# A change to a kernel

A Trainium2 kernel in raw Bass. Each change is traced through the code before it is run; then its result is given, and at the end why.

## The inputs

From the reference program:

~~~python
kernel_name = 'mk_early_fusion_d2_tok_img512_r4_8cd5a3'
~~~

The reference program's inputs, by name, type and shape:

~~~text
x: float32 [16, 112, 112, 3]
txt: float32 [16, 77, 128]
L0_tok_conv_w: float32 [16, 16, 15, 128]
L0_tok_conv_b: float32 [128]
L0_tok_gamma: float32 [128]
L0_tok_beta: float32 [128]
L0_tok_dense_w: float32 [128, 128]
L0_tok_dense_b: float32 [128]
L0_attn_in_proj_w: float32 [384, 128]
L0_attn_in_proj_b: float32 [384]
L0_attn_out_proj_w: float32 [128, 128]
L0_attn_out_proj_b: float32 [128]
L0_attn_t: float32 [8]
L0_ffn_Wr: float32 [128, 4]
L0_ffn_br: float32 [4]
L0_ffn_Wgate: float32 [4, 128, 4]
L0_ffn_bgate: float32 [4, 4]
L0_ffn_W1: float32 [16, 128, 512]
L0_ffn_W3: float32 [16, 128, 512]
L0_ffn_W2: float32 [16, 512, 128]
L1_attn_Wx0: float32 [128, 1280]
L1_attn_Wh0: float32 [256, 1280]
L1_attn_b0: float32 [1280]
L1_attn_Wx1: float32 [256, 1280]
L1_attn_Wh1: float32 [256, 1280]
L1_attn_b1: float32 [1280]
L1_attn_Wfc: float32 [256, 128]
L1_attn_bfc: float32 [128]
L1_ffn_W1: float32 [8, 128, 256]
L1_ffn_b1: float32 [8, 256]
L1_ffn_W2: float32 [8, 256, 128]
L1_ffn_b2: float32 [8, 128]
L1_ffn_Wg: float32 [128, 8]
L1_ffn_bg: float32 [8]
~~~

## The kernel

This version passes the check below. Parts that the changes do not touch are left out, as marked.

~~~python
import math
from contextlib import ExitStack
import concourse.bass as bass
from concourse import mybir
F32 = mybir.dt.float32
F32R = mybir.dt.float32r
BF16 = mybir.dt.bfloat16
F16 = mybir.dt.float16
I32 = mybir.dt.int32
ALU = mybir.AluOpType
ACT = mybir.ActivationFunctionType
AX = mybir.AxisListType.X
P = 128
BATCH, SIDE, COLORS = 16, 112, 3
# ... lines 15 to 19 left out
SEQ = PATCHES + WORDS
TOKENS = SEQ * BATCH
NBLK = 4
BLK = TOKENS // NBLK
TILES = TOKENS // SEQ
D = 128
# ... lines 26 to 40 left out
KH = RH // P
# ... lines 42 to 49 left out
H_SCALE = 1024.0
W_SCALE = 64.0
ROUND = 4
LAG = 3
HID_SCALE = 4.0
# ... lines 55 to 63 left out
NT1 = (TOKENS + E1 * (P - 1)) // P
XR = XW2 // 2 + 8
F_ROW = 2 * F0
X1_LOADS = (0, 1, 3, 7, 12, 17, NT1)
CONV_B, GAMMA, BETA, DENSE_B, OUT_B, FC_B, QKV_B = 0, 1, 2, 3, 4, 5, 6
FB1 = QKV_B + 6
NCOLS = FB1 + E1 * C1
C_ID, C_DIST, C_SEL = 0, P, P + SEQ
# ... lines 72 to 77 left out
def build(nc, taps_in, patches_in, txt_in, cols_in, const_in, dense_in, qkvw_in, outw_in, heads_in, w0_in,
# ... lines 79 to 83 left out
    with ExitStack() as ctx:
# ... lines 85 to 94 left out
        def sg(name):
            if name not in sems:
                sems[name] = ctx.enter_context(nc.semaphore(name))
            return sems[name]
# ... lines 99 to 105 left out
        bank = [b[:, :] for b in low_banks] + [quad[:, i, :] for i in range(4)]
        stream = sb("stream", [P, TOKENS])
        xn = sb("xn", [P, TOKENS])
        mean_mat = sb("mean_mat", [P, P])
        cols = sb("cols", [P, NCOLS])
        const = sb("const", [P, NCONST])
        eps = sb("eps", [P, 3])
        half_mean = sb("half_mean", [P, 2, 32])
        spread_row = sb("spread_row", [P, 2, P])
        warm = sb("warm", [P, 1])
        one = sb("one", [P, 1])
        ident = const[:, C_ID:C_ID + P]
# ... lines 118 to 128 left out
            def view(words, parts=P):
                a = over[0:parts, at[0]:at[0] + words]
                at[0] += words
                assert at[0] <= end, (at[0], end)
                return a
            return view, at
        view, at = region(0)
        sq = view(NBLK * BLK).rearrange("p (u n) -> p u n", u=NBLK)
# ... lines 137 to 144 left out
        view, at = region(LOADED)
# ... lines 146 to 148 left out
        view, at = region(STAGE + 2 * W0, LOADED)
# ... lines 150 to 160 left out
        view, at = region(STAGE)
# ... lines 162 to 188 left out
        view, at = region(REC_AT + 4 * W0, X16_AT)
        tile_hot = view(COMBOS * NT // 2, SEQ).bitcast(F16).rearrange("p (c n) -> p c n", c=COMBOS)
        view, at = region(PAIR_AT)
# ... lines 192 to 194 left out
        view, at = region(PAIR_AT)
# ... lines 196 to 205 left out
        view, at = region(0, POST, post)
        hist = view(KH * TOKENS).rearrange("p (t n) -> p t n", t=SEQ)
# ... lines 208 to 221 left out
        fc_w = view(KH * D).rearrange("p (k n) -> p k n", k=KH)
# ... lines 223 to 225 left out
        view, at = region(Y_AT, POST, post)
        y_all = view(COMBOS * D, SEQ).rearrange("p (t k d) -> p t k d", k=PICKS, t=TILES)
        mixed = view(TILES * D, SEQ).rearrange("p (t d) -> p t d", t=TILES)
        view, at = region(X16_AT)
        f_raw = view(E1 * F0).rearrange("p (e n) -> p e n", e=E1)
        b2 = view(E1 * F_ROW // 2, 1).bitcast(F16).rearrange("p (e s d) -> p e s d", e=E1, s=F_ROW // D)
# ... lines 232 to 237 stand in the diff
        xrow16 = xrow.rearrange("p t n -> p (t n)").bitcast(F16).rearrange("p (t n) -> p t n", t=TILES)
        xs = view(NT1 * XR).rearrange("p (t n) -> p t n", t=NT1)
        xs16 = xs.rearrange("p t n -> p (t n)").bitcast(F16).rearrange("p (t n) -> p t n", t=NT1)
        ID = D
        PADS = NT1
# ... lines 243 to 245 left out
        view, at = region(REC_AT)
        fc_sb = view(2 * BLK).rearrange("p (u n) -> p u n", u=2)
# ... lines 248 to 256 left out
        expert1_at = view(2 * NT1, 1).bitcast(I32).rearrange("p (a i) -> p a i", a=2)
# ... lines 258 to 260 left out
        y1_sb = view(NT1 * D).rearrange("p (i d) -> p i d", i=NT1)
        assert at[0] <= X16_AT
        view, at = region(0, POST, post)
# ... lines 264 to 269 left out
        def col(i):
            return cols[:, i:i + 1]
        def blk(t, j):
            return t[:, j * BLK:(j + 1) * BLK]
# ... lines 274 to 278 left out
        AGAIN = {"tok": 0, "ln1": 0, "ln2": 0, "ln3": 0, "ln4": 1}
        STAGES = {"tok": 1, "ln1": 2, "ln2": 3, "ln3": 4, "ln4": 5}
        NORM = {"tok": 0, "ln1": 2, "ln2": 2 + NBLK, "ln3": 2 + 2 * NBLK, "ln4": 2 + 3 * NBLK}
        def normed(eng, tag, blocks=NBLK):
            eng.wait_ge(sg("normed"), NORM[tag] + AGAIN[tag] + blocks)
        def norm_pe(pe, tag, src, banks, wait, between=lambda: None):
            n = len(src)
            for j in range(n):
                wait(pe, j)
                pe.matmul(banks[j][:, 0:src[j].shape[1]], mean_mat[:, :], src[j], start=True, stop=True
                          ).then_inc(sg("mean"), 1)
            pe.wait_ge(sg("spread_row"), SPREAD_ROWS)
            for j in range(n):
                variance_of(pe, tag, j, src[j].shape[1] // 2, banks[n])
            between()
            pe.wait_ge(sg("inverted"), STAGES[tag] + AGAIN[tag])
            for j in range(n):
                scale_of(pe, j, src[j].shape[1] // 2, banks[j])
        def variance_of(pe, tag, j, width, out):
            pe.wait_ge(sg("squared"), NORM[tag] + j + 1)
            for h in range(2):
                ins = pe.matmul(out[32 * j:32 * j + 32, 0:width], half_mean[:, h, :],
                                sq[:, j, h * width:(h + 1) * width], start=h == 0, stop=h == 1)
            ins.then_inc(sg("variance"), 1)
        def scale_of(pe, j, width, out):
            part = slice(32 * j, 32 * j + 32)
            for h in range(2):
                ins = pe.matmul(out[:, h * width:(h + 1) * width], spread_row[part, h, :],
                                sq[part, 0, 0:width], start=True, stop=True)
            ins.then_inc(sg("scale_ps"), 1)
        def norm_act(act, tag, dst, banks, e, between=lambda: None):
            n = len(dst)
            act.wait_ge(sg("filled"), 5)
            act.activation(warm[:, :], warm[:, :], ACT.Sqrt)
            for j in range(n):
                act.wait_ge(sg("centred"), NORM[tag] + j + 1)
                act.activation(sq[:, j, 0:dst[j].shape[1]], dst[j], ACT.Square).then_inc(sg("squared"), 1)
            between()
            act.wait_ge(sg("variance"), NORM[tag] + n)
            width = dst[0].shape[1] // 2
            act.activation(sq[0:32 * n, 0, 0:width], banks[n][0:32 * n, 0:width], ACT.Sqrt,
                           bias=eps[0:32 * n, e:e + 1]).then_inc(sg("deviation"), 1)
        def norm_dve(dve, tag, src, dst, banks, between=lambda: None, ahead=lambda: None):
            n = len(dst)
            for j in range(n):
                dve.wait_ge(sg("mean"), NORM[tag] + j + 1)
                dve.tensor_tensor(dst[j], src[j], banks[j][:, 0:src[j].shape[1]], ALU.subtract
                                  ).then_inc(sg("centred"), 1)
            ahead()
            dve.wait_ge(sg("deviation"), STAGES[tag])
            width = dst[0].shape[1] // 2
            dve.reciprocal(sq[0:32 * n, 0, 0:width], sq[0:32 * n, 0, 0:width]).then_inc(sg("inverted"), 1)
            between()
            for j in range(n):
                dve.wait_ge(sg("scale_ps"), NORM[tag] + AGAIN[tag] + j + 1)
                dve.tensor_tensor(dst[j], dst[j], banks[j][:, 0:src[j].shape[1]], ALU.mult).then_inc(sg("normed"), 1)
        xn_blocks = [blk(xn, j) for j in range(NBLK)]
        st_blocks = [blk(stream, j) for j in range(NBLK)]
        conv_blocks = [conv[:, j * EBLK:(j + 1) * EBLK] for j in range(2)]
        emb_blocks = [emb[:, j * EBLK:(j + 1) * EBLK] for j in range(2)]
        PARTS = (slice(0, RCH // 2), slice(RCH // 2, RCH))
# ... lines 340 to 359 left out
        def w_high(act, e):
# ... lines 361 to 363 left out
            act.activation(w_half(e, 0), w_raw(e), ACT.Copy, scale=W_SCALE).then_inc(sg("w_high"), 1)
            if e in LOW_POOL:
                act.activation(w_raw(e), w_raw(e), ACT.Copy, scale=W_SCALE).then_inc(sg("w_scaled"), 1)
        def w_low_pool(pool, e):
            pool.wait_ge(sg("w_scaled"), LOW_POOL.index(e) + 1)
            pool.tensor_tensor(w_half(e, 1), w_raw(e), w_half(e, 0), ALU.subtract).then_inc(sg("w_low"), 1)
        def w_low_dve(dve, e):
            dve.wait_ge(sg("w_high"), e + 1)
            dve.scalar_tensor_tensor(out=w_half(e, 1), in0=w_raw(e), scalar=W_SCALE, in1=w_half(e, 0),
                                     op0=ALU.mult, op1=ALU.subtract).then_inc(sg("w_low_dve"), 1)
# ... lines 374 to 387 left out
        def tok_pool(pool):
            pool.memset(mean_mat[:, :], 1.0 / D).then_inc(sg("filled"), 1)
            pool.memset(eps[:, 0:1], 1e-3).then_inc(sg("filled"), 1)
            pool.memset(eps[:, 1:2], 1e-5).then_inc(sg("filled"), 1)
# ... lines 392 to 396 left out
            pool.memset(warm[:, :], 0.0).then_inc(sg("filled"), 1)
            pool.memset(eps[:, 2:3], 1e-5 / H_SCALE ** 2).then_inc(sg("filled"), 1)
# ... lines 399 to 411 left out
        def tok_pe(pe):
# ... lines 413 to 424 left out
            norm_pe(pe, "tok", conv_blocks, bank[2:6], lambda e, j: e.wait_ge(sg("conv_sb"), j + 1))
# ... lines 426 to 436 left out
        def distance_bias(dve):
# ... lines 438 to 444 left out
            dve.reciprocal(slope[:, 3, :], slope[:, 2, :]).then_inc(sg("slope"), 1)
# ... lines 446 to 451 left out
        def tok_dve(dve):
# ... lines 453 to 467 left out
            dve.tensor_copy(const16[:, K_ID:K_ID + P], ident).then_inc(sg("const16"), 1)
# ... lines 469 to 581 left out
        def att_act(act):
# ... lines 583 to 586 left out
            def step(m, u):
# ... lines 588 to 592 left out
                if here(m, 3, BATCH + 2):
                    for a in range(2):
# ... lines 595 to 597 left out
                        act.activation(attT[:, a].rearrange("p j k -> p (j k)"), bank[2 + a][0:SEQ, 0:HALF * SEQ],
                                       ACT.Copy).then_inc(sg(f"turned{a}"), 1)
                if here(m, 0, BATCH - 1):
# ... lines 601 to 603 left out
                    for w in range(4):
                        ins = act.activation(qk[:, u % 2, w, :], bank[0][:, w * SEQ:(w + 1) * SEQ], ACT.Identity,
                                             bias=col(QKV_B + w))
# ... lines 607 to 617 left out
        def att_dve(dve):
            norm_dve(dve, "ln1", [st_blocks[j] for j in WORDS_FIRST], [xn_blocks[j] for j in WORDS_FIRST], bank)
            dve.wait_ge(sg("decay"), 1)
            def step(m, u):
# ... lines 622 to 637 left out
                if here(m, 2, BATCH + 1):
# ... lines 639 to 642 left out
                    dve.reciprocal(srec[:, v, :], ssum[:, v, :]).then_inc(sg("srec"), 1)
# ... lines 644 to 649 left out
            for j in range(NBLK):
                dve.wait_ge(sg("projected"), j + 1)
                dve.scalar_tensor_tensor(out=st_blocks[j], in0=bank[2 + j][:, 0:BLK], scalar=col(OUT_B),
                                         in1=st_blocks[j], op0=ALU.add, op1=ALU.add).then_inc(sg("attended"), 1)
# ... lines 654 to 666 left out
        HALF_BLK = BLK // 2
# ... lines 668 to 674 left out
        AFTER = {"taken": 1, "logit_shift": 2, "expert_f": 3, "place": 4, "expert_at": 5, "src_row": 6, "dst_row": 7,
# ... lines 676 to 689 left out
        def ffn_sp(sp):
# ... lines 691 to 706 left out
            for w in range(7):
                if w == 0:
                    sp.wait_ge(sg("inverted"), STAGES["ln2"])
                    sp.wait_ge(sg("scale_ps"), NORM["ln2"] + NBLK)
# ... lines 711 to 720 left out
        def ffn_pool(pool):
            for e in LOW_POOL[3:]:
                w_low_pool(pool, e)
            for c in range(COMBOS // 2):
                if c == 0:
                    pool.wait_ge(sg("route_dve"), AFTER["place"])
# ... lines 727 to 740 left out
            pool.wait_ge(sg("route_dve"), AFTER["src_row"])
            for i in range(LOOK):
                fetch(i)
            pool.wait_ge(sg("route_dve"), AFTER["dst_row"])
# ... lines 745 to 751 left out
        def ffn_pe(pe):
            norm_pe(pe, "ln2", st_blocks, bank, lambda e, j: e.wait_ge(sg("attended"), j + 1))
# ... lines 754 to 765 left out
            pe.wait_ge(sg("route_dve"), AFTER["taken"])
# ... lines 767 to 773 left out
            pe.wait_ge(sg("route_dve"), AFTER["expert_f"])
            pe.transpose(EXPERT[0:1, 0:SEQ], expert_f[:, 1:2], ident[0:SEQ, 0:SEQ]).then_inc(sg("route_pe"), 1)
# ... lines 776 to 790 left out
            def expert_of(i):
                return nc.values_load(expert_at[0:1, i:i + 1], engines=(mybir.EngineType.PE,), min_val=0,
                                      max_val=(E0 - 1) * 2 * W0,
                                      skip_runtime_bounds_check_because="expert_f is the minimum with the last expert")
# ... lines 795 to 816 left out
            pe.wait_ge(sg("route_dve"), AFTER["expert_at"])
            pe.wait_ge(sg("w_low"), len(LOW_POOL))
            pe.wait_ge(sg("w_low_dve"), len(LOW_DVE) - len(LATE))
            at_of = {0: expert_of(0)}
            for i in range(PE_AHEAD):
                turn(i)
            pe.wait_ge(sg("route_dve"), AFTER["dst_row"])
# ... lines 824 to 847 left out
            pe.wait_ge(sg("bias"), 1)
            for t in range(TILES):
# ... lines 850 to 857 left out
                if t >= QUARTER and t % QUARTER == 1:
                    centre_pe(j - 1, j).then_inc(sg("mean"), 1)
            centre_pe(NBLK - 1, NBLK, slice(0, HALF_BLK))
            centre_pe(NBLK - 1, NBLK + 1, slice(HALF_BLK, BLK)).then_inc(sg("mean"), 1)
            variance_of(pe, "ln3", NBLK - 2, HALF_BLK, LN3_ROWS)
            variance_of(pe, "ln3", NBLK - 1, HALF_BLK, LN3_ROWS)
            pe.wait_ge(sg("inverted"), STAGES["ln3"])
            pe.wait_ge(sg("centred"), LN3 + 1)
            pe.matmul(LN3_BANK[0][:, FIRST_COLS], spread_row[0:32, 0, :], sq[0:32, 0, FIRST_COLS], start=True, stop=True
                      ).then_inc(sg("scale_ps"), 1)
        def rest_of_scales(pe):
            pe.wait_ge(sg("inverted"), STAGES["ln3"] + 1)
            pe.wait_ge(sg("normed"), LN3 + 1)
            pe.matmul(LN3_BANK[0][:, FIRST.stop * BATCH:HALF_BLK], spread_row[0:32, 0, :],
                      sq[0:32, 0, FIRST.stop * BATCH:HALF_BLK], start=True, stop=True)
            pe.matmul(LN3_BANK[0][:, HALF_BLK:BLK], spread_row[0:32, 1, :], sq[0:32, 0, 0:HALF_BLK], start=True, stop=True
                      ).then_inc(sg("scale_ps"), 1)
            for j in range(1, NBLK):
                pe.wait_ge(sg("centred"), LN3 + j + 1)
                scale_of(pe, j, HALF_BLK, LN3_BANK[j])
        def ffn_act(act):
# ... lines 879 to 881 left out
            for j in range(NBLK):
                act.wait_ge(sg("rows_ps"), j + 1)
                act.activation(x16[:, j * QUARTER:(j + 1) * QUARTER, 0, :],
                               bank[ROWS_BANK[j]][0:SEQ, :].rearrange("p (t d) -> p t d", t=QUARTER), ACT.Copy,
                               scale=H_SCALE).then_inc(sg("x16_high"), 1)
            act.wait_ge(sg("route_dve"), AFTER["logit_shift"])
# ... lines 888 to 890 left out
            def turned(i):
# ... lines 892 to 894 left out
                act.activation(xT[:, i % 4, :], T_bank, ACT.Copy).then_inc(sg("xT"), 1)
            def high(i):
# ... lines 897 to 899 left out
                act.activation(hidT[:, i % 2, 0, :], hidT_bank[i % 2], ACT.Copy).then_inc(sg("hid_high"), 1)
# ... lines 901 to 923 left out
            def centred(j):
                act.wait_ge(sg("mean"), LN3 + j + 1)
                act.activation(sq[:, j, 0:BLK], LN3_BANK[j][:, 0:BLK], ACT.Square).then_inc(sg("squared"), 1)
                act.activation(xn_blocks[j], LN3_BANK[j][:, 0:BLK], ACT.Copy).then_inc(sg("centred"), 1)
# ... lines 928 to 939 left out
            act.wait_ge(sg("variance"), LN3 + NBLK)
            act.activation(sq[:, 0, 0:HALF_BLK], LN3_ROWS[:, 0:HALF_BLK], ACT.Sqrt, bias=eps[:, 2:3],
                           scale=1.0 / H_SCALE ** 2).then_inc(sg("deviation"), 1)
        def route(dve):
# ... lines 944 to 950 left out
            dve.wait_ge(sg("route_pe"), AFTER["logits"])
# ... lines 952 to 976 left out
            dve.tensor_tensor(by_expert(taken[:, 0:EW]), per_group(groups(second)[:, :, 0, :]),
                              groups(second)[:, :, 1:, :], ALU.mult).then_inc(sg("route_dve"), 1)
# ... lines 979 to 982 left out
            dve.tensor_tensor(prob, logit0, spread(top_p[:, 0, :]), ALU.subtract).then_inc(sg("route_dve"), 1)
            def rows_low(j):
                dve.wait_ge(sg("x16_high"), j + 1)
                dve.scalar_tensor_tensor(out=x16[:, j * QUARTER:(j + 1) * QUARTER, 1, :],
                                         in0=bank[ROWS_BANK[j]][0:SEQ, :].rearrange("p (t d) -> p t d", t=QUARTER),
                                         scalar=H_SCALE, in1=x16[:, j * QUARTER:(j + 1) * QUARTER, 0, :],
                                         op0=ALU.mult, op1=ALU.subtract).then_inc(sg("x16_low"), 1)
            def tiles(a):
                return tiles_of[:, a, 8:8 + E0]
            dve.wait_ge(sg("route_pe"), AFTER["prefix"])
# ... lines 993 to 1004 left out
            dve.tensor_scalar(expert_f[:, 1:2], expert_f[:, 0:1], float(E0 - 1), float(2 * W0), ALU.min, ALU.mult
                              ).then_inc(sg("route_dve"), 1)
# ... lines 1007 to 1014 left out
            dve.scalar_tensor_tensor(out=place[:, 2, :], in0=place[:, 1, :], scalar=-float(P), in1=place[:, 0, :],
                                     op0=ALU.mult, op1=ALU.add).then_inc(sg("route_dve"), 1)
            dve.wait_ge(sg("route_dve"), AFTER["place"])
# ... lines 1018 to 1026 left out
            dve.wait_ge(sg("route_pe"), AFTER["expert_ps"])
            dve.tensor_copy(expert_at, EXPERT[0:1, 0:NT]).then_inc(sg("route_dve"), 1)
# ... lines 1029 to 1035 left out
            dve.wait_ge(sg("route_pe"), AFTER["table"])
            link(dve, dve.tensor_reduce(src_f, TABLE[:, 0:PICKS * NT].rearrange("p (k i) -> p i k", k=PICKS), AX, ALU.add))
            dve.tensor_scalar(src_row, src_f, -1.0, 0.0, ALU.add, ALU.max).then_inc(sg("route_dve"), 1)
# ... lines 1039 to 1046 left out
            dve.scalar_tensor_tensor(out=dst_row, in0=row_f[:, 0:NT], scalar=-1.0, in1=src_f, op0=ALU.add, op1=ALU.add
                                     ).then_inc(sg("route_dve"), 1)
# ... lines 1049 to 1057 left out
            link(dve, dve.reciprocal(top_p[:, 1, :], top_p[:, 0, :]))
            link(dve, dve.tensor_tensor(pick, pick, spread(top_p[:, 1, :]), ALU.mult))
            picks = pick.rearrange("p (t i) k -> p t i k", t=TILES)
            link(dve, dve.tensor_scalar(picks[:, :, 0, :], picks[:, :, 0, :], 1.0 / (float(GROUPS) ** 0.5 * HID_SCALE * W_SCALE), None,
# ... lines 1062 to 1069 left out
        def ffn_dve(dve):
            norm_dve(dve, "ln2", st_blocks, xn_blocks, bank)
            route(dve)
            def low(i):
                dve.wait_ge(sg("hid_high"), i + 1)
                dve.tensor_tensor(hidT[:, i % 2, 1, :], hidT_bank[i % 2], hidT[:, i % 2, 0, :], ALU.subtract
# ... lines 1076 to 1082 left out
            for i in range(NT + 3):
                if i >= 3:
                    keep(i - 3)
                if i < NT:
# ... lines 1087 to 1090 left out
                    dve.scalar_tensor_tensor(out=hid[:, i % 2, :], in0=bank[2 + i % 2],
                                             scalar=HID_SCALE / (H_SCALE * W_SCALE), in1=silu[:, i % 2, :],
# ... lines 1093 to 1098 left out
                if w is not None:
                    dve.wait_ge(sg("rec_high"), w + 1)
                    for part, scale in REC_PARTS:
                        ins = dve.scalar_tensor_tensor(out=rec_w[:, w, 1, part], in0=rec_raw[:, part], scalar=scale,
                                                       in1=rec_w[:, w, 0, part], op0=ALU.mult, op1=ALU.subtract)
                    ins.then_inc(sg("rec_low"), 1)
            biases(dve)
            for g in range(TILES // 2):
# ... lines 1107 to 1119 left out
                if g >= 2 and g % 2 == 0:
                    j = g // 2 - 1
                    add_rows(dve, st_blocks[j], bank[MIX_BANK[j]][:, 0:BLK], j + 1)
            add_rows(dve, st_blocks[NBLK - 1][:, 0:HALF_BLK], bank[MIX_BANK[NBLK - 1]][:, 0:HALF_BLK], NBLK)
            add_rows(dve, st_blocks[NBLK - 1][:, HALF_BLK:BLK], bank[1][:, 0:HALF_BLK], NBLK + 1)
# ... lines 1125 to 1127 left out
        def biases(dve):
            dve.tensor_tensor(centre, ident, mean_mat[:, :], ALU.subtract).then_inc(sg("bias"), 1)
            dve.wait_ge(sg("recb_in"), 16)
            for s in range(3):
                link(dve, dve.tensor_copy(bias_cast[0:96, :, s, :], bias_raw[0:96]))
                if s < 2:
                    link(dve, dve.tensor_tensor(bias_raw[0:96], bias_raw[0:96], bias_cast[0:96, :, s, :], ALU.subtract))
            for s in range(3):
                dve.tensor_copy(bias_part[32 * s:32 * s + 32], bias_cast[32 * s:32 * s + 32, :, s, :])
            for step in range(PAIR):
                for part, scale in ((slice(0, 2 * KH), H_SCALE * W_SCALE / 2), (slice(2 * KH, GCH), H_SCALE * W_SCALE)):
                    ins = dve.tensor_scalar(
                        bias_sel[0:96, :].rearrange("p (m s b) -> p m s b", m=GCH, s=PAIR)[:, part, step, :],
                        const[0:96, C_SEL:C_SEL + GW].rearrange("p (m b) -> p m b", m=GCH)[:, part],
                        scale, None, ALU.mult)
# ... lines 1143 to 1149 stand in the diff
        def pair_banks(l, q):
            return bank[4 * l + 2 * q], bank[4 * l + 2 * q + 1]
        def wave(eng, both):
            for t in range(2 * BEHIND):
# ... lines 1154 to 1159 left out
        def rec_sp(sp):
            sp.wait_ge(sg("routed"), NBLK + 1)
            sp.dma_start(fc_w, fcw_in).then_inc(sg("fcw_in"), 16)
            sp.dma_start(b2_row, fb2_in.rearrange("(z e) d -> z e d", z=1)).then_inc(sg("fg_in"), 16)
            sp.dma_start(fg_w, fg_in).then_inc(sg("fg_in"), 16)
            sp.dma_start(fg_b, fgb_in.broadcast_to([SEQ, E1])).then_inc(sg("fg_in"), 16)
            for u in range(2):
                half = slice(u * E1 // 2, (u + 1) * E1 // 2)
                sp.dma_start(f_raw[:, half, :], f_in[half].rearrange("e p n -> p e n")).then_inc(sg("f_in"), 16)
        def rec_pool(pool):
            normed(pool, "ln3", 1)
            def load(t, q):
                if here(t, 2 * PAIR, SEQ):
                    pool.wait_ge(sg("pre_y0"), t - 3)
                if isinstance(t, int) and t in (FIRST.stop, FIRST.stop + PAIR):
                    normed(pool, "ln3", 2 if t == FIRST.stop else NBLK + 1)
# ... lines 1176 to 1180 left out
                pool.tensor_tensor(xcur_parts[:, q, :, 1, :], rows, xcur_parts[:, q, :, 0, :], ALU.subtract
                                   ).then_inc(sg("xcur"), PAIR)
            load(0, 0)
            def both(t, u):
                if u % PAIR == 0 and here(t, 0, SEQ - 4):
                    load(t + PAIR, 1 - u // PAIR)
                if here(t, BEHIND + 1, SEQ + BEHIND):
# ... lines 1188 to 1190 left out
                    pool.tensor_copy(hist_k[:, :, bass.ds(t - BEHIND - 1, 1), :].rearrange("p k t b -> p k (t b)"),
                                     hfull[:, 1, v, :].rearrange("p (k b) -> p k b", k=KH)
                                     ).then_inc(sg("hist"), 1)
            for t in range(2 * BEHIND):
                both(t, t % 4)
            with pool.Fori(2, SEQ // 4) as i:
                for u in range(4):
# ... lines 1198 to 1203 stand in the diff
            def chunks(l, q, w, operand, out, which):
                x, y = pair_banks(l, q)
                for m in which:
                    at = (x, m * 64) if m < XCH else (y, (m - XCH) * 64)
# ... lines 1208 to 1214 left out
            BOTH = slice(0, PAIR * 2 * BATCH)
# ... lines 1216 to 1220 left out
                                  "p (a b) -> p a b", b=BATCH), start=True, stop=False, skip_group_check=True)
            def own(l, t, u, states):
                out = slice(u % PAIR * 32, u % PAIR * 32 + 32)
                for which, name in ((IFC, "pre_x"), (OM, "pre_y")):
# ... lines 1225 to 1238 stand in the diff
            start_bias(0, 0)
            pe.wait_ge(sg("xcur"), PAIR)
            chunks(0, 0, WX0, xcur[:, 0], BOTH, IFC).then_inc(sg("pre_x0"), 1)
            chunks(0, 0, WX0, xcur[:, 0], BOTH, OM).then_inc(sg("pre_y0"), 1)
            rest_of_scales(pe)
            def both(t, u):
# ... lines 1245 to 1260 left out
                if here(t, PAIR, SEQ + 1):
                    if odd == 0:
                        if isinstance(t, int) and t in (PAIR, 2 * PAIR):
                            normed(pe, "ln3", t + 1)
                        start_bias(1, 1 - q)
                        if isinstance(t, int) and t == SEQ:
# ... lines 1267 to 1269 left out
                    else:
                        for which, name in ((IFC[1:], "pre_x1"), (OM, "pre_y1")):
                            mm = from_first(q, 1, which)
                            if isinstance(t, int) and t == PAIR + 1:
                                mm.then_inc(sg(name), 1)
# ... lines 1275 to 1282 stand in the diff
            def gates_x(l, n):
                act.wait_ge(sg(f"sum_x{l}"), n)
                act.activation(gates[:, l, 0:3 * SW], pre[:, l, 0:3 * SW], ACT.Tanh, scale=UNSCALE
                               ).then_inc(sg(f"gates{l}"), 1)
            def gate_out(l, n):
                act.wait_ge(sg(f"sum_y{l}"), 2 * n - 1)
                act.activation(gates[:, l, OUT:OUT + SW], pre[:, l, 3 * SW:4 * SW], ACT.Sigmoid, scale=UNSCALE)
            def memory(l, n):
                act.wait_ge(sg(f"sum_y{l}"), 2 * n)
                act.activation(gates[:, l, MEM:MEM + SW], pre[:, l, 4 * SW:5 * SW], ACT.Tanh, scale=UNSCALE
                               ).then_inc(sg(f"tanh_c{l}"), 1)
            def cell_of(l, n):
                act.wait_ge(sg(f"cell{l}"), n)
                act.activation(tanh_c[:, l], gates[:, l, CELL:CELL + SW], ACT.Tanh, scale=0.5).then_inc(sg(f"tanh_c{l}"), 1)
            def both(t, u):
                for l, n, there in ((0, t + 1, here(t, 0, SEQ - 1)),
                                    (1, t - BEHIND + 1, here(t, BEHIND, SEQ + BEHIND - 1))):
                    if there:
                        gates_x(l, n)
# ... lines 1302 to 1318 stand in the diff
                dve.wait_ge(sg("centred"), LN3 + j + 1)
                dve.wait_ge(sg("scale_ps"), LN3 + n + 1)
                dve.tensor_tensor(xn_blocks[j][:, cols_of], xn_blocks[j][:, cols_of], LN3_BANK[j][:, cols_of], ALU.mult
                                  ).then_inc(sg("normed"), 1)
            for l in range(2):
                dve.memset(gates[:, l, CELL:CELL + SW], 0.0).then_inc(sg("cell_zero"), 1)
            dve.wait_ge(sg("cell_zero"), 2)
            dve.wait_ge(sg("deviation"), STAGES["ln3"])
            dve.reciprocal(sq[:, 0, FIRST_COLS], sq[:, 0, FIRST_COLS]).then_inc(sg("inverted"), 1)
            apply(0)
            rest = slice(FIRST.stop * BATCH, HALF_BLK)
            dve.reciprocal(sq[:, 0, rest], sq[:, 0, rest]).then_inc(sg("inverted"), 1)
# ... lines 1331 to 1338 left out
            def products(l, n):
                dve.wait_ge(sg(f"gates{l}"), n)
                dve.scalar_tensor_tensor(out=prod[:, l], in0=gates[:, l, 0:2 * SW], scalar=1.0,
                                         in1=gates[:, l, CAND:CAND + 2 * SW], op0=ALU.add, op1=ALU.mult
                                         ).then_inc(sg(f"part{l}"), 1)
            def new_cell(l, n):
                dve.wait_ge(sg(f"part{l}"), n * 3 - 2)
# ... lines 1346 to 1350 left out
            def new_state(l, n, u):
                if l == 1 and isinstance(n, int) and n > SEQ - 6:
                    dve.wait_ge(sg("hist"), n - 4)
                dve.wait_ge(sg(f"tanh_c{l}"), 2 * n - 1)
                dve.scalar_tensor_tensor(out=out_h[:, l], in0=gates[:, l, OUT:OUT + SW], scalar=H_SCALE,
                                         in1=tanh_c[:, l], op0=ALU.mult, op1=ALU.mult).then_inc(sg(f"part{l}"), 1)
            def store_state(l, n, u):
                dve.wait_ge(sg(f"part{l}"), n * 3 - 1)
# ... lines 1359 to 1363 left out
                dve.scalar_tensor_tensor(out=high, in0=mem, scalar=H_SCALE, in1=scaled, op0=ALU.mult, op1=ALU.add)
                dve.scalar_tensor_tensor(out=full, in0=mem, scalar=H_SCALE, in1=scaled, op0=ALU.mult, op1=ALU.add
                                         ).then_inc(sg(f"part{l}"), 1)
            def store_low(l, n, u):
                dve.wait_ge(sg(f"part{l}"), n * 3)
                dve.tensor_tensor(pair_of(l, u)[:, :, 1, :], hfull[:, l, u, :].rearrange("p (k b) -> p k b", k=KH),
                                  pair_of(l, u)[:, :, 0, :], ALU.subtract).then_inc(sg(f"state{l}"), 1)
            def both(t, u):
# ... lines 1372 to 1377 left out
                if first_layer:
                    sum_part(0, n0, u, "x")
                if ending:
                    store_state(1, n1 - 1, v)
                if first_layer:
# ... lines 1383 to 1388 stand in the diff
                    sum_part(0, n0, u, "y", KH, KH)
                    new_state(0, n0, u)
                if second_layer:
                    sum_part(1, n1, u, "x")
                if first_layer:
# ... lines 1394 to 1397 left out
                    store_low(0, n0, u)
                if isinstance(t, int) and t < NBLK:
                    apply(t + 1)
                if second_layer:
                    products(1, n1)
# ... lines 1403 to 1412 stand in the diff
        T1_banks = [bank[b].bitcast(F16)[:, 0:XW2] for b in (0, 1)]
        up1_banks = [bank[b][:, 0:H1] for b in (2, 3)]
        y1_banks = [bank[b][:, 0:2 * D].rearrange("p (s d) -> p s d", s=2) for b in (4, 5)]
        OUT1_BANK = (6, 7, 0, 1)
        TURN_AHEAD1, DOWN_LAG1 = 2, 2
        x1_load = [next(g for g in range(len(X1_LOADS) - 1) if i < X1_LOADS[g + 1]) for i in range(NT1)]
        def last_sp(sp):
# ... lines 1420 to 1429 left out
            sp.wait_ge(sg("y1_out"), 16 * NT1)
            for j in range(NBLK):
                sp.dma_start(y1[:, j * QUARTER:(j + 1) * QUARTER, :],
                             y1_dram[j * BLK:(j + 1) * BLK, :].rearrange("(p t) d -> p t d", p=SEQ)
                             ).then_inc(sg(f"y1_in{j}"), 16)
            for j in range(NBLK):
                sp.wait_ge(sg("final"), j + 1)
                sp.dma_start(blk(out, j), st_blocks[j]).then_inc(sg("out"), 16)
            sp.wait_ge(sg("out"), NBLK * 16)
        def last_pool(pool):
            pool.wait_ge(sg("centred"), NORM["ln4"] + NBLK)
# ... lines 1441 to 1448 left out
            pool.wait_ge(sg("route_dve"), AFTER["slot"])
            for t in range(TILES):
# ... lines 1451 to 1454 left out
                if t == TILES // 2 - 1:
                    pool.memset(warm[:, :], 0.0).then_inc(sg("numbers"), 1)
            for i in range(NT1):
                pool.wait_ge(sg("y_sb"), NT + i + 1)
                pool.indirect_dma_start(y1_dram, bass.IndirectOffsetOnAxis(
                    xs[:, i, ID:ID + 1].bitcast(mybir.dt.uint32), 0), y1_sb[:, i, :], None).then_inc(sg("y1_out"), 16)
        KEPT = 44
        def keep_clock(pe, out, n):
            for _ in range(n):
# ... lines 1464 to 1471 stand in the diff
                mm = pe.matmul(bank[7][0:SEQ, t * E1:(t + 1) * E1], xn[:, t * SEQ:(t + 1) * SEQ], fg_w,
                               start=True, stop=True)
                if t % 2 == 1 and t < TILES - 2:
                    keep_clock(pe, bank[6], 1)
            mm.then_inc(sg("f_logits"), 1)
            def rows_of(j):
                for t in range(j * QUARTER, (j + 1) * QUARTER):
                    mm = pe.transpose(bank[ROWS1_BANK[j]][0:SEQ, t % QUARTER * D:(t % QUARTER + 1) * D],
                                      xn[:, t * SEQ:(t + 1) * SEQ], ident)
# ... lines 1481 to 1483 left out
            pe.wait_ge(sg("route_dve"), AFTER["taken1"])
# ... lines 1485 to 1493 left out
            pe.wait_ge(sg("route_dve"), AFTER["expert1_f"])
            for a in range(2):
                mm = pe.transpose(EXPERT1[0:1, a * SEQ:(a + 1) * SEQ], expert1_f[:, 1 + a:2 + a], ident[0:SEQ, 0:SEQ])
# ... lines 1497 to 1504 left out
            def expert_of(i):
                return nc.values_load(expert1_at[0:1, 0, i:i + 1], engines=(mybir.EngineType.PE,), min_val=0,
                                      max_val=(E1 - 1) * F_ROW,
                                      skip_runtime_bounds_check_because="expert1_f is the minimum with the last expert")
# ... lines 1509 to 1520 left out
            def down(i, r):
# ... lines 1522 to 1526 left out
                for c in range(C1):
                    hh, hl = (hid1T[:, i % 3, s, c * P:(c + 1) * P] for s in range(2))
                    both = weights[:, :, H1 + c * P:H1 + (c + 1) * P]
                    pe.matmul(y_bank, hh, both, start=c == 0, stop=False, skip_group_check=True)
                    pe.matmul(y_bank[:, 0], hl, both[:, 0], start=False, stop=False, skip_group_check=True)
# ... lines 1532 to 1545 stand in the diff
                if i + TURN_AHEAD1 < NT1:
                    turn(i + TURN_AHEAD1)
                if i < NT1:
                    up(i, at_of[i])
                if i >= DOWN_LAG1:
                    down(i - DOWN_LAG1, at_of[i - DOWN_LAG1])
            for t in range(TILES):
# ... lines 1553 to 1555 left out
                mm = pe.transpose(bank[OUT1_BANK[j]][:, t % QUARTER * SEQ:(t % QUARTER + 1) * SEQ], y1[:, t, :],
                                  ident[0:SEQ, 0:SEQ])
# ... lines 1558 to 1560 left out
        def f_high(act, e):
            act.activation(fw[:, e * F_ROW:e * F_ROW + F0], f_raw[:, e, :], ACT.Copy, scale=W_SCALE
                           ).then_inc(sg("f_high"), 1)
        def f_low(dve, e):
            dve.wait_ge(sg("f_high"), e + 2)
            high = fw[:, e * F_ROW:e * F_ROW + F0]
            dve.scalar_tensor_tensor(out=fw[:, e * F_ROW + F0:(e + 1) * F_ROW], in0=f_raw[:, e, :], scalar=W_SCALE,
                                     in1=high, op0=ALU.mult, op1=ALU.subtract).then_inc(sg("f_low"), 1)
        def b2_low(dve):
            dve.wait_ge(sg("f_high"), 1)
            dve.scalar_tensor_tensor(out=b2[:, :, 1, :], in0=b2_row, scalar=HID_SCALE * W_SCALE, in1=b2[:, :, 0, :],
                                     op0=ALU.mult, op1=ALU.subtract).then_inc(sg("f_low"), 1)
            dve.tensor_scalar(f_bias, cols[:, FB1:FB1 + E1 * C1], HID_SCALE, None, ALU.mult).then_inc(sg("f_bias"), 1)
        def last_act(act):
            def first_halves():
# ... lines 1576 to 1582 stand in the diff
            for j in range(NBLK):
                act.wait_ge(sg("rows_ps"), NBLK + j + 1)
                act.activation(xrow16[:, j * QUARTER:(j + 1) * QUARTER, 0:D],
                               bank[ROWS1_BANK[j]][0:SEQ, :].rearrange("p (t d) -> p t d", t=QUARTER), ACT.Copy,
                               scale=H_SCALE).then_inc(sg("x16_high"), 1)
            def turned(i):
# ... lines 1589 to 1591 left out
                act.activation(x1T[:, i % 4, :], T1_banks[i % 2], ACT.Copy).then_inc(sg("xT"), 1)
# ... lines 1593 to 1596 left out
            act.wait_ge(sg("route_dve"), AFTER["expert1"])
# ... lines 1598 to 1600 left out
            for i in range(NT1):
                if i + TURN_AHEAD1 < NT1:
# ... lines 1603 to 1607 left out
                for c in range(C1):
                    ins = act.activation(hid1[:, i % 2, c * P:(c + 1) * P], up1_banks[i % 2][:, c * P:(c + 1) * P], ACT.Relu,
                                         bias=f_bias[:, bass.ds(r + c, 1)], scale=HID_SCALE / (H_SCALE * W_SCALE))
                ins.then_inc(sg("f_relu"), 1)
                act.wait_ge(sg("f_relu"), i + 1)
                if i >= 3:
                    act.wait_ge(sg("y_ps"), NT + i - 2)
                act.activation(hid1T[:, i % 3, 0, :], hid1[:, i % 2, :], ACT.Copy).then_inc(sg("f_hid_high"), 1)
        def last_dve(dve):
            def first_halves():
# ... lines 1618 to 1624 stand in the diff
                return tiles1[:, a, 8:8 + E1]
            def rows_low(j):
                dve.wait_ge(sg("x16_high"), NBLK + j + 1)
                dve.scalar_tensor_tensor(out=xrow16[:, j * QUARTER:(j + 1) * QUARTER, D:2 * D],
                                         in0=bank[ROWS1_BANK[j]][0:SEQ, :].rearrange("p (t d) -> p t d", t=QUARTER),
                                         scalar=H_SCALE, in1=xrow16[:, j * QUARTER:(j + 1) * QUARTER, 0:D],
                                         op0=ALU.mult, op1=ALU.subtract).then_inc(sg("x16_low"), 1)
# ... lines 1632 to 1635 left out
            dve.wait_ge(sg("fg_in"), 48)
# ... lines 1637 to 1644 left out
            dve.tensor_tensor(taken_tiles, chosen, spread(best[:, 1]), ALU.is_equal).then_inc(sg("route_dve"), 1)
            rows_low(0)
            rows_low(1)
            dve.wait_ge(sg("route_pe"), AFTER["prefix1"])
            link(dve, dve.tensor_scalar(tiles(5), PREFIX1[0:SEQ, EW1:EW1 + E1], 1.0 / P, 0.5 - 0.5 / P, ALU.mult, ALU.add))
            link(dve, dve.tensor_scalar(tiles(0), tiles(5), WHOLE, WHOLE, ALU.add, ALU.subtract))
            for a in range(3):
                link(dve, dve.tensor_tensor(tiles(a + 1), tiles(a), tiles1[:, a, 8 - (1 << a):8 - (1 << a) + E1], ALU.add))
            link(dve, dve.tensor_tensor(tiles(5), tiles(3), tiles(0), ALU.subtract))
# ... lines 1654 to 1659 left out
            dve.tensor_copy(slot, slot_f).then_inc(sg("route_dve"), 1)
# ... lines 1661 to 1663 left out
            dve.tensor_scalar(expert1_f[:, 2:3], expert1_f[:, 0:1], float(E1 - 1), float(C1), ALU.min, ALU.mult
                              ).then_inc(sg("route_dve"), 1)
            rows_low(2)
            rows_low(3)
            dve.wait_ge(sg("route_pe"), AFTER["expert1_ps"])
            dve.tensor_copy(expert1_at, EXPERT1[0:1, 0:2 * SEQ].rearrange("p (a i) -> p a i", a=2)[:, :, 0:NT1]
                            ).then_inc(sg("route_dve"), 1)
            for e in range(LOW_AHEAD, E1):
                f_low(dve, e)
            def low(i):
# ... lines 1674 to 1676 left out
                dve.tensor_tensor(hid1T[:, i % 3, 1, :], hid1[:, i % 2, :], hid1T[:, i % 3, 0, :], ALU.subtract
# ... lines 1678 to 1682 left out
            for i in range(NT1 + DOWN_LAG1):
                if i >= DOWN_LAG1:
                    keep(i - DOWN_LAG1)
                if i < NT1:
                    low(i)
            for j in range(NBLK):
                dve.wait_ge(sg("out_ps"), j + 1)
                rows = st_blocks[j].rearrange("d (p t) -> d t p", t=QUARTER)
                dve.scalar_tensor_tensor(out=rows, in0=bank[OUT1_BANK[j]][:, 0:BLK].rearrange("d (t p) -> d t p", t=QUARTER),
                                         scalar=1.0 / (HID_SCALE * W_SCALE), in1=rows, op0=ALU.mult, op1=ALU.add
# ... lines 1693 to 1793 left out
~~~

## The check

Each version is built for the chip and then run in the instruction-level simulator with its race detector on. The run must end, and the outputs must be finite and agree with the reference within bounds. A version can fail by a data race, a semaphore race, a deadlock, NaN or inf, wrong values, a read of memory that it has not written, or a refusal by the build. The simulator fills memory that was never written with NaN and refuses most reads of bytes that still belong to an earlier tile.

## Change 1, to the kernel above

~~~diff
--- before.py
+++ after.py
@@ -232,6 +232,7 @@
         b2_row = view(E1 * D, 1).rearrange("p (e d) -> p e d", e=E1)
         f_bias = view(E1 * C1)
         ones = view(P // 2, 1).bitcast(F16)
+        centre1 = view(P)
         view, at = region(Y_AT, POST, post)
         fw = view(E1 * F_ROW // 2).bitcast(F16)
         xrow = view(TILES * XR, SEQ).rearrange("p (t n) -> p t n", t=TILES)
@@ -1143,7 +1144,14 @@
                 ins.then_inc(sg("bias"), 1)
         BEHIND = 2 * PAIR
         FC_BANK = (2, 3, 0, 1)
-        FC_AFTER = {SEQ - 1: ((0, 0),), SEQ + 1: ((0, 1),), SEQ + 2: ((1, 0), (1, 1)), SEQ + 3: ((2, 0), (2, 1))}
+        LN4_BANKS = [bank[i] for i in (*FC_BANK, 4)]
+        FC_AFTER = {SEQ - 1: ((0, 0),), SEQ: ((0, 1),), SEQ + 1: ((1, 0),), SEQ + 2: ((1, 1), (2, 0)),
+                    SEQ + 3: ((2, 1), (3, 0)), SEQ + 4: ((3, 1),)}
+        SPLIT = SEQ - 4
+        FC_PARTS = [(j, slice(0, BLK)) for j in range(NBLK - 1)]
+        FC_OUT = [bank[b] for b in (*FC_BANK, 6)]
+        FC_PARTS += [(NBLK - 1, slice(0, SPLIT * BATCH - (NBLK - 1) * BLK)),
+                     (NBLK - 1, slice(SPLIT * BATCH - (NBLK - 1) * BLK, BLK))]
         CAND, CELL, OUT, MEM = 2 * SW, 3 * SW, 4 * SW, 5 * SW
         xn_steps = xn[:, :].rearrange("p (t b) -> p t b", b=BATCH)
         hist_k = hist.rearrange("p t n -> p (t n)").rearrange("p (k t b) -> p k t b", k=KH, b=BATCH)
@@ -1198,6 +1206,22 @@
                     both(i * 4 + u, u)
             for t in range(SEQ // 4 * 4, SEQ + BEHIND + 1):
                 both(t, t % 4)
+        def connected(act, n):
+            j, part = FC_PARTS[n]
+            act.wait_ge(sg("fc"), n + 1)
+            if n >= 2:
+                act.wait_ge(sg("recurred"), min(n, NBLK - 1) - 1)
+            act.activation(fc_sb[:, j % 2, part], FC_OUT[n][:, part], ACT.Identity, bias=col(FC_B),
+                           scale=1.0 / H_SCALE).then_inc(sg("fc_sb"), 1)
+        def add_connected(dve, n):
+            j, part = FC_PARTS[n]
+            dve.wait_ge(sg("fc_sb"), n + 1)
+            dve.tensor_tensor(st_blocks[j][:, part], st_blocks[j][:, part], fc_sb[:, j % 2, part], ALU.add
+                              ).then_inc(sg("recurred"), 1)
+        def centre1_pe(pe, j):
+            pe.wait_ge(sg("centre1"), 1)
+            pe.wait_ge(sg("recurred"), j + 1 if j < NBLK - 1 else len(FC_PARTS))
+            pe.matmul(LN4_BANKS[j][:, 0:BLK], centre1, st_blocks[j], start=True, stop=True).then_inc(sg("mean"), 1)
         def rec_pe(pe):
             pe.wait_ge(sg("bias"), PAIR + 1)
             pe.wait_ge(sg("rec_low"), 7)
@@ -1225,14 +1249,15 @@
                     for k in range(KH):
                         mm = chunks(l, u // PAIR, (WH0, WH1)[l] + k, states[k], out, which)
                     mm.then_inc(sg(f"{name}{l}"), 1)
-            def connect(j, k):
+            def connect(n, k):
+                j, part = FC_PARTS[n]
                 if k == 0:
                     pe.wait_ge(sg("fcw_in"), 16)
-                    pe.wait_ge(sg("hist"), ((j + 1) * BLK + BATCH - 1) // BATCH)
+                    pe.wait_ge(sg("hist"), (j * BLK + part.stop + BATCH - 1) // BATCH)
                     pe.wait_ge(sg("sum_x0"), SEQ - 2 if j < 2 else SEQ)
                     pe.wait_ge(sg("sum_y0"), 2 * (SEQ - 2 if j < 2 else SEQ))
-                mm = pe.matmul(bank[FC_BANK[j]][:, 0:BLK], fc_w[:, k, :],
-                               blk(hist_k[:, k].rearrange("p t b -> p (t b)"), j),
+                mm = pe.matmul(FC_OUT[n][:, part], fc_w[:, k, :],
+                               blk(hist_k[:, k].rearrange("p t b -> p (t b)"), j)[:, part],
                                start=(k == 0), stop=(k == KH - 1))
                 if k == KH - 1:
                     mm.then_inc(sg("fc"), 1)
@@ -1275,8 +1300,9 @@
                 for j, k in FC_AFTER.get(t, ()) if isinstance(t, int) else ():
                     connect(j, k)
             wave(pe, both)
+            centre1_pe(pe, 0)
             for k in range(KH):
-                connect(NBLK - 1, k)
+                connect(NBLK, k)
         UNSCALE = 1.0 / (H_SCALE * W_SCALE)
         def rec_act(act):
             act.activation(warm[:, :], warm[:, :], ACT.Sigmoid)
@@ -1302,17 +1328,15 @@
                         gate_out(l, n)
                         cell_of(l, n)
                         memory(l, n)
+                if isinstance(t, int) and t in (SEQ + 2, SEQ + 3):
+                    connected(act, t - SEQ - 2)
             wave(act, both)
-            for j in range(NBLK):
-                if j == NBLK - 1:
-                    act.wait_ge(sg("fg_in"), 48)
-                    act.activation(b2[:, :, 0, :], b2_row, ACT.Copy, scale=HID_SCALE * W_SCALE
-                                   ).then_inc(sg("f_high"), 1)
-                act.wait_ge(sg("fc"), j + 1)
-                if j >= 2:
-                    act.wait_ge(sg("recurred"), j - 1)
-                act.activation(fc_sb[:, j % 2], bank[FC_BANK[j]][:, 0:BLK], ACT.Identity, bias=col(FC_B),
-                               scale=1.0 / H_SCALE).then_inc(sg("fc_sb"), 1)
+            connected(act, 2)
+            connected(act, 3)
+            act.wait_ge(sg("fg_in"), 48)
+            act.activation(b2[:, :, 0, :], b2_row, ACT.Copy, scale=HID_SCALE * W_SCALE
+                           ).then_inc(sg("f_high"), 1)
+            connected(act, 4)
         def rec_dve(dve):
             def apply(n):
                 j, cols_of = (0, FIRST_COLS) if n == 0 else (0, REST_COLS) if n == 1 else (n - 1, slice(0, BLK))
@@ -1383,6 +1407,10 @@
                     sum_part(0, n0, u, "y", 0, KH)
                 if ending:
                     store_low(1, n1 - 1, v)
+                if isinstance(t, int) and t == SEQ + 2:
+                    dve.tensor_tensor(centre1, ident, mean_mat[:, :], ALU.subtract).then_inc(sg("centre1"), 1)
+                if isinstance(t, int) and t in (SEQ + 3, SEQ + 4):
+                    add_connected(dve, t - SEQ - 3)
                 if first_layer:
                     products(0, n0)
                     new_cell(0, n0)
@@ -1403,10 +1431,8 @@
                     new_cell(1, n1)
                     sum_part(1, n1, u, "y", KH, KH)
             wave(dve, both)
-            for j in range(NBLK):
-                dve.wait_ge(sg("fc_sb"), j + 1)
-                dve.tensor_tensor(st_blocks[j], st_blocks[j], fc_sb[:, j % 2], ALU.add).then_inc(sg("recurred"), 1)
-        LN4_BANKS = [bank[i] for i in (*FC_BANK, 4)]
+            for n in range(2, len(FC_PARTS)):
+                add_connected(dve, n)
         ROWS1_BANK = (5, 6, 2, 3)
         PREFIX1, EXPERT1 = bank[4], bank[0]
         EW1 = TILES * E1
@@ -1464,8 +1490,15 @@
                 pe.matmul(out[:, 0:4 * P], ident16, ident16.rearrange("p (z n) -> p z n", z=1).broadcast_to([P, 4, P]),
                           start=True, stop=True, skip_group_check=True)
         def last_pe(pe):
-            norm_pe(pe, "ln4", st_blocks, LN4_BANKS, lambda e, j: e.wait_ge(sg("recurred"), j + 1),
-                    lambda: keep_clock(pe, bank[6], 8))
+            for j in range(1, NBLK):
+                centre1_pe(pe, j)
+            for j in range(NBLK):
+                variance_of(pe, "ln4", j, HALF_BLK, LN4_BANKS[NBLK])
+            keep_clock(pe, bank[6], 8)
+            pe.wait_ge(sg("inverted"), STAGES["ln4"] + AGAIN["ln4"])
+            for j in range(NBLK):
+                pe.wait_ge(sg("centred"), NORM["ln4"] + j + 1)
+                scale_of(pe, j, HALF_BLK, LN4_BANKS[j])
             pe.wait_ge(sg("fg_in"), 48)
             for t in range(TILES):
                 normed(pe, "ln4", t * NBLK // TILES + 1)
@@ -1532,14 +1565,14 @@
                 bias = b2.rearrange("p e s d -> p (e s d)")[0:1, bass.ds(r, F_ROW)].rearrange("p (s d) -> p s d", s=F_ROW // D)
                 pe.matmul(y_bank, ones[0:1, :], bias[:, 0:2], start=False, stop=True,
                           skip_group_check=True).then_inc(sg("y_ps"), 1)
+            pe.wait_ge(sg("route_dve"), AFTER["expert1"])
+            at_of = [expert_of(i) for i in range(NT1)]
             pe.wait_ge(sg("numbers"), NUMBERS + 5)
             keep_clock(pe, bank[7], KEPT)
-            pe.wait_ge(sg("route_dve"), AFTER["expert1"])
             pe.wait_ge(sg("f_low"), E1 + 1)
             pe.wait_ge(sg("numbers"), NUMBERS + 4)
             pe.wait_ge(sg("x16_high"), NBLK + NBLK)
             pe.wait_ge(sg("x16_low"), NBLK + NBLK)
-            at_of = [expert_of(i) for i in range(NT1)]
             for i in range(NT1 + DOWN_LAG1):
                 for k in range(TURN_AHEAD1) if i == 0 else ():
                     turn(k)
@@ -1576,7 +1609,24 @@
                 act.wait_ge(sg("f_in"), 32)
                 for e in range(LOW_FIRST):
                     f_high(act, e)
-            norm_act(act, "ln4", xn_blocks, LN4_BANKS, 1, first_halves)
+            def squared(j):
+                act.wait_ge(sg("mean"), NORM["ln4"] + j + 1)
+                act.activation(sq[:, j, 0:BLK], LN4_BANKS[j][:, 0:BLK], ACT.Square).then_inc(sg("squared"), 1)
+            def centred(j):
+                act.activation(xn_blocks[j], LN4_BANKS[j][:, 0:BLK], ACT.Copy).then_inc(sg("centred"), 1)
+            act.activation(warm[:, :], warm[:, :], ACT.Sqrt)
+            squared(0)
+            centred(0)
+            squared(1)
+            centred(1)
+            squared(2)
+            squared(3)
+            centred(2)
+            first_halves()
+            act.wait_ge(sg("variance"), NORM["ln4"] + NBLK)
+            act.activation(sq[:, 0, 0:HALF_BLK], LN4_BANKS[NBLK][:, 0:HALF_BLK], ACT.Sqrt, bias=eps[:, 1:2]
+                           ).then_inc(sg("deviation"), 1)
+            centred(3)
             for e in range(LOW_FIRST, E1):
                 f_high(act, e)
             act.activation(warm[:, :], warm[:, :], ACT.Relu)
@@ -1618,7 +1668,12 @@
                 b2_low(dve)
                 dve.memset(tiles1, 0.0)
                 link(dve, dve.memset(taken1[:, EW1:EW1 + E1], 0.0))
-            norm_dve(dve, "ln4", st_blocks, xn_blocks, LN4_BANKS, ahead=first_halves)
+            first_halves()
+            dve.wait_ge(sg("deviation"), STAGES["ln4"])
+            dve.reciprocal(sq[:, 0, 0:HALF_BLK], sq[:, 0, 0:HALF_BLK]).then_inc(sg("inverted"), 1)
+            for j in range(NBLK):
+                dve.wait_ge(sg("scale_ps"), NORM["ln4"] + AGAIN["ln4"] + j + 1)
+                dve.tensor_tensor(xn_blocks[j], xn_blocks[j], LN4_BANKS[j][:, 0:BLK], ALU.mult).then_inc(sg("normed"), 1)
             def spread(v):
                 return v.rearrange("p (t z) -> p t z", z=1).broadcast_to([SEQ, TILES, E1])
             def tiles(a):
~~~

### Trace

1. The diff in order.
   - It adds `centre1 = view(P)` after `ones`.
   - It moves `LN4_BANKS` up (banks 2, 3, 0, 1, 4), rewrites `FC_AFTER`, and cuts block 3 in two, giving `FC_PARTS` with 5 entries and `FC_OUT` on banks 2, 3, 0, 1, 6.
   - New helpers are `connected` (ACT), `add_connected` (DVE) and `centre1_pe` (PE). `connect` takes a part number.
   - PE runs `centre1_pe(pe, 0)` before the last connect. ACT runs parts 0 and 1 at t = SEQ+2 and SEQ+3, then 2, 3, `b2` and 4. DVE makes `centre1` at SEQ+2 and adds parts 0 and 1 at SEQ+3 and SEQ+4.
   - ln4 is written out by hand: PE centres through `centre1`, ACT squares and copies from PSUM, DVE inverts and multiplies.
   - `at_of` is loaded before `keep_clock`.

2. Part arithmetic. TILES = 16, so TOKENS = 16·SEQ and BLK = 4·SEQ. The cut is (SEQ-4)·16 - 12·SEQ = 4·SEQ - 64. Part 3 is columns 0 to 4·SEQ-64 of block 3, and part 4 is the last 64. Their hist waits are (16·SEQ-64+15)//16 = SEQ-4 and SEQ. Part 0 waits for ceil(SEQ/4). Each wait covers the columns that the matmul reads.

3. Does the fc order match the count? `FC_AFTER` finishes part 0 at SEQ, part 1 at SEQ+2, part 2 at SEQ+3 and part 3 at SEQ+4; `connect(NBLK, k)` follows. Each increments fc once, so part n gives n+1, which is what `connected` waits for.

4. Banks 0 to 3 belong to layer 0 through `pair_banks(0, q)`. Parts 0 and 1 go to banks 2 and 3 behind `sum_x0` ≥ SEQ-2 and `sum_y0` ≥ 2(SEQ-2). Those waits suffice if the last two steps use q = 0. The branch `t == SEQ` under `odd == 0` shows an even SEQ, and an even SEQ with those waits fits SEQ ≡ 2 mod 4. The guard is unchanged and part 1 only moves one step earlier, to SEQ+1, after all layer 0 matmuls are issued. Parts 2 and 3 wait for the full SEQ counts.

5. Part 4 writes bank 6, which is `pair_banks(1, 1)`, a layer 1 bank. Is a gate sum of layer 1 still being read there? The part waits hist ≥ SEQ, met by the Pool copy of step SEQ-1. That copy follows DVE's final state, which follows the last sums out of banks 4 to 7. The chain closes it.

6. Deadlock in the wave. ACT at SEQ+2 waits fc ≥ 1, from PE at SEQ. DVE at SEQ+3 waits fc_sb ≥ 1, set by ACT at the end of SEQ+2. ACT at SEQ+3 waits fc ≥ 2, from PE at SEQ+2. That PE step needs `state1` ≥ SEQ-2, which DVE stores at SEQ+2, and for part 2 hist 3·SEQ/4 and the layer 0 sums. DVE at SEQ+4 waits fc_sb ≥ 2. PE's part 3 at SEQ+3 needs hist SEQ-4; Pool writes step SEQ-5 at t = SEQ. Every edge points to an earlier point. DVE's adds stand after `store_low(1, ...)`, so the state that PE wants at that step is already out.

7. Do all waves reach SEQ+4? Pool's loop stops at `SEQ + BEHIND + 1` exclusive, that is SEQ+4. The tail of `wave` is left out, but the last layer 1 state is stored one step after t = SEQ+3, so DVE must reach it.

8. fc_sb slots. Parts 0 and 2 share slot 0, parts 1, 3 and 4 slot 1. `min(n, NBLK - 1) - 1` gives recurred ≥ 1 for n = 2, 2 for n = 3 and 2 for n = 4. Part 2 overwrites slot 0 after add 0; part 3 overwrites slot 1 after add 1; part 4 takes other columns of slot 1. All are ordered.

9. fc_sb sits at `REC_AT` and is now written before layer 1 has ended. Could live recurrent weights lie there? The placement lines are left out. If `rec_w` starts there, the 8·SEQ words cover at most 1024, which is within its first entry, plausibly `WX0`, whose last matmul PE issued before the fc increment. PE completes matmuls in order by the Trainium skill's TensorE page, so that case would be ordered. Layer 1 data at this place would race. No printed line puts it there, so the doubt stays open.

10. `centre1` costs 128 words (512 bytes) in the region from `X16_AT`; `fw` and `xrow` live in `post`. DVE writes it at SEQ+2 from `ident` and `mean_mat`, both SBUF, and PE waits `centre1` ≥ 1. Operands start at partition 0. Matrix I - 1/128 is symmetric, so lhsT needs no transpose.

11. PE centring. j = 0 writes bank 2 after recurred ≥ 1: ACT's read of bank 2 precedes fc_sb 1, which precedes add 0. j = 1 and 2 follow likewise with banks 3 and 0. j = 3 waits recurred ≥ 5, after both bank 1 and bank 6 were read. Hence `keep_clock(pe, bank[6], 8)` is also behind the read of part 4. `centre1_pe(pe, 0)` stands before part 4's connect, and add 0 does not depend on it.

12. ln4 counts. NORM is 14. mean rises 15 to 18 in j order. squared runs 0, 1, 2, 3 and centred 0, 1, 2, 3, with the copy of 3 after the Sqrt. Variance waits squared 15 to 18; the Sqrt waits variance 18 and then overwrites sq[:, 0], already consumed. Deviation reaches 5; inverted reaches 6 = STAGES + AGAIN. `scale_of(j)` overwrites bank j only after centred 14+j+1, which covers both ACT reads. Centred 3 waits for nothing that needs the scales, so no cycle arises.

13. Removed DVE waits. DVE multiplies `xn_blocks[j]` after scale_ps 15+j+1; PE issued that scale after ACT's centred copy, so the ACT write is ordered transitively. Old readers of xn in Pool fed xcur, then PE, long before mean 15. Values agree: eps column 1 is 1e-5 as before, and the banks hold the centred stream.

14. Dropped `filled` ≥ 5 on ACT: earlier norms on the same engine already waited for it before `warm`. Pool's later memset of `warm` follows AFTER["slot"], which is behind x16_high and thus ACT's Relu warm-up.

15. Neighbours. The `b2` activation now precedes part 4, still behind fg_in 48 and first on f_high, so `f_low` counts hold. Pool's centred 18 now comes from ACT and implies recurred 5. `at_of` reads `expert1_at` after its wait, and neither `numbers` nor that wait depends on later PE work. Unprinted waits on `recurred` with the old total of 4 cannot be excluded.

16. The counts, banks and chains close. The riskiest new access is the early write of `fc_sb` at SEQ+2; its order rests on fc ≥ 1 and the end of layer 0, with the placement unseen. A race there is the leading alternative; the forecast is a pass.

Verdict before the run: it passes the check (chance of passing: 80 in 100).

### Result

The version passed the check.

## Why change 1 passed

A near version failed with a data race:

~~~text
PsumBankConflict: PSUM bank conflict (core 0): Activation READ(bank1) and the earlier PE WRITE(bank1) both use PSUM bank 1, partitions 0-31, and nothing orders them: the earlier instruction is PE instruction #16297 and engine Activation is only synchronized with PE instructions through #16294.
Prior Instruction I-9878 :  PE Matmult out=[dt.float32@bank1_set+440:[[512, 128], [1, 64]]] in=[dt.float32@post_62_set+3968:[[24576, 128], [1, 64]], dt.float32@post_62_set+6368:[[24576, 128], [1, 128]]] start_tensor_calc=False stop_tensor_calc=True tile_size=(128, 128) tile_position=(0, 0)  update:S[fc]++1
[cut]
~~~

From that version to this one:

~~~diff
--- before.py
+++ after.py
@@ -1150,4 +1150,5 @@
         SPLIT = SEQ - 4
         FC_PARTS = [(j, slice(0, BLK)) for j in range(NBLK - 1)]
+        FC_OUT = [bank[b] for b in (*FC_BANK, 6)]
         FC_PARTS += [(NBLK - 1, slice(0, SPLIT * BATCH - (NBLK - 1) * BLK)),
                      (NBLK - 1, slice(SPLIT * BATCH - (NBLK - 1) * BLK, BLK))]
@@ -1211,5 +1212,5 @@
             if n >= 2:
                 act.wait_ge(sg("recurred"), min(n, NBLK - 1) - 1)
-            act.activation(fc_sb[:, j % 2, part], bank[FC_BANK[j]][:, part], ACT.Identity, bias=col(FC_B),
+            act.activation(fc_sb[:, j % 2, part], FC_OUT[n][:, part], ACT.Identity, bias=col(FC_B),
                            scale=1.0 / H_SCALE).then_inc(sg("fc_sb"), 1)
         def add_connected(dve, n):
@@ -1256,5 +1257,5 @@
                     pe.wait_ge(sg("sum_x0"), SEQ - 2 if j < 2 else SEQ)
                     pe.wait_ge(sg("sum_y0"), 2 * (SEQ - 2 if j < 2 else SEQ))
-                mm = pe.matmul(bank[FC_BANK[j]][:, part], fc_w[:, k, :],
+                mm = pe.matmul(FC_OUT[n][:, part], fc_w[:, k, :],
                                blk(hist_k[:, k].rearrange("p t b -> p (t b)"), j)[:, part],
                                start=(k == 0), stop=(k == KH - 1))
~~~

The easiest place to break is the tail of block 3, which is now connected in two parts. `connected(3)` waits `sg("fc")` ≥ 4, met once PE finishes part 3, and `recurred` ≥ 2, which covers no later PE work. None of PE's waits before part 4 (`centre1`, `recurred` ≥ 1, `fcw_in`, `hist` and the layer 0 sums) covers ACT's read of part 3, so PE may run `connect(NBLK, k)` while ACT is still reading it.

The two parts name disjoint columns, but the Trainium skill's PSUM page decides by bank and 32-partition quadrant, not by address. `FC_OUT = [bank[b] for b in (*FC_BANK, 6)]` sends part 3 to bank 1 and part 4 to bank 6, and both `connect` and `connected` index it by `n`.

The near version used `bank[FC_BANK[j]]`, so both parts with j = 3 shared bank 1. The message shows it: the PE write starts at `bank1_set+440`, 64 columns wide, with `update:S[fc]++1`. That is part 4's closing matmul. ACT was synchronized only through #16294, likely part 3's last matmul. The message describes the reader only as an Activation READ of bank 1, so `connected(3)` is likely.

Bank 6 is free by then: part 4 waits `hist` ≥ SEQ, behind layer 1's last sums. Bank 1 is next written by `centre1_pe(pe, 3)`, after `recurred` ≥ 5, which follows both ACT reads.

The trace in hindsight. The forecast was right. Steps 5 and 11 carry most of it: bank 6 is free of layer 1 sums, and the centring of block 3 waits for all five adds. The trace leaves a gap, though: it never asks whether PE's part 4 may run while ACT reads part 3, which is the risk that `FC_OUT` removes; step 1 lists bank 6 without saying why. Step 9 guessed at the placement under `fc_sb`, step 7 leaned on the left-out tail of `wave`, and step 15 left possible unseen waits on `recurred`. The pass shows that the simulator found no race or deadlock from these; it settles nothing about the chip.

To carry over. When one PSUM output block is split so that an engine reads the first part while PE still computes the next, check that the parts lie in different banks or quadrants, or that PE waits for the read; disjoint columns of one bank are not enough.
